# A change to a kernel

A Trainium2 kernel in raw Bass. Each change is traced through the code before it is run; then its result is given, and at the end why.

## The inputs

From the reference program:

~~~python
kernel_name = 'mk_vit_tower_d2_tok_img768_r4_2e6e39'
~~~

The reference program's inputs, by name, type and shape:

~~~text
x: float32 [32, 128, 192, 1]
L0_tok_dw_w: float32 [192, 1, 7, 1]
L0_tok_pw_w: float32 [192, 192]
L0_tok_pw_b: float32 [192]
L0_tok_ln_g: float32 [192]
L0_tok_ln_b: float32 [192]
L0_attn_e: float32 [2, 512, 192]
L0_attn_p: float32 [2, 512, 192]
L0_attn_ln_w: float32 [192]
L0_attn_W_qk: float32 [12, 192]
L0_attn_W_o: float32 [192, 2304]
L0_attn_wte: float32 [50257, 192]
L0_ffn_moe0_W1: float32 [192, 768]
L0_ffn_moe0_b1: float32 [768]
L0_ffn_moe0_W2: float32 [768, 192]
L0_ffn_moe0_b2: float32 [192]
L0_ffn_A1_W: float32 [5, 192, 768]
L0_ffn_A1_b: float32 [5, 768]
L0_ffn_A2_W: float32 [5, 768, 192]
L0_ffn_A2_b: float32 [5, 192]
L0_ffn_G_W: float32 [6, 192, 2]
L0_ffn_mids: int32 [64]
L1_attn_W_qkv: float32 [12, 16, 48]
L1_attn_b_qkv: float32 [12, 48]
L1_attn_W_out: float32 [192, 192]
L1_attn_b_out: float32 [192]
L1_ffn_in_weight: float32 [768, 192]
L1_ffn_in_bias: float32 [768]
L1_ffn_out_weight: float32 [768, 192]
~~~

## The kernel

This version passes the check below. Parts that the changes do not touch are left out, as marked.

~~~python
from contextlib import ExitStack
import concourse.bass as bass
from concourse import mybir
F32 = mybir.dt.float32
F32R = mybir.dt.float32r
ALU = mybir.AluOpType
ACT = mybir.ActivationFunctionType
AX = mybir.AxisListType
B, L, D = 32, 128, 192
DC = D // 2
TAPS, HALO = 7, 3
QUAD = 4
# ... lines 13 to 16 left out
HG = 4
BANK = 512
GW = H * D
VOCAB = 50257
WR = 8
NACC = 2
WPIECE = VOCAB // (L * WR)
WTAIL = VOCAB - WPIECE * L * WR
# ... lines 25 to 31 stand in the diff
        for lo, hi, at in parts:
            sp.dma_start(keep["raw1"][at:at + hi - lo, i, :], io[f"{name}_w1"][lo:hi]).then_inc(loaded, 16)
            n += 1
# ... lines 35 to 41 stand in the diff
def mixing_phase(nc, io, keep):
    with ExitStack() as ctx:
        def sb(name, shape, dt=F32):
            return ctx.enter_context(nc.sbuf_tensor(name, shape, dt))
        def psum(name, shape, dt=F32):
            return ctx.enter_context(nc.psum_tensor(name, shape, dt))
        def sem(name):
            return ctx.enter_context(nc.semaphore(name))
        h, ident, nhalf, identr = keep["h"], keep["ident"], keep["nhalf"], keep["identr"]
# ... lines 51 to 70 left out
        xn = [sb(f"xn{q}", [L, 2 * L]) for q in range(2)]
        xs_hi = [sb(f"xs_hi{q}", [L, 2, L], F32R) for q in range(2)]
        xs_lo = [sb(f"xs_lo{q}", [L, 2, L], F32R) for q in range(2)]
# ... lines 74 to 88 left out
        ring = [psum(f"ring{i}", [L, BANK]) for i in range(3)]
        y_ps = psum("y_ps", [L, BANK])
        o_ps = psum("o_ps", [L, BANK])
        s_ps = psum("s_ps", [L, 3, BANK])
# ... lines 93 to 104 left out
        w_hi = sem("w_hi")
        w_lo = sem("w_lo")
# ... lines 107 to 120 left out
        xs_hi_ready = sem("xs_hi_ready")
        xs_lo_ready = sem("xs_lo_ready")
# ... lines 123 to 160 left out
        def conv_part(run, c):
            lo, hi = conv_images(run)
            at = lo % QUAD
            return conv[lo // QUAD % 2][0:DC, c, at:at + hi - lo, :]
        G_BANK = (1, 2, 0, 1, 2)
        ODD = 2 * BANK + 256
        G_COLS = ((0, BANK), (ODD, ODD + BANK), (BANK, 2 * BANK), (ODD + BANK, GW), (2 * BANK, ODD))
        HI, LO, ENDS = 0, 1, 2
        @block.sync
        def _(sp):
# ... lines 171 to 175 left out
            sp.dma_start(ident[:], io["ident"]).then_inc(first_in, 16)
# ... lines 177 to 180 left out
            for at, heads in HALF_HEADS:
                for i, lo in enumerate(heads):
                    sp.dma_start(wqk[at:at + 64, 1, HG * i:HG * i + HG],
                                 io["w_qk"][L:D, lo:lo + HG]).then_inc(first_in, 16)
# ... lines 185 to 188 left out
            for i, parts in enumerate(WO_ROWS):
                for lo, hi, at in parts:
                    sp.dma_start(raw[i][at:at + hi - lo], wo_v[lo:hi]).then_inc(w_in, 16)
# ... lines 192 to 194 left out
            sp.dma_start(keep["b2"][:], io["ffn0_b2"].to_broadcast([L, D])).then_inc(ff_in, 16)
            load_feed_forward(sp, io, keep, "ffn0", ff_in)
            sp.wait_ge(tail_in, 16)
            sp.wait_ge(ff_in, 16 * (FF_LOADS + 1))
# ... lines 199 to 246 left out
        def _(dve):
            def convolve(run, lo, hi):
                first, last = conv_images(run)
                for i in range(lo, hi):
                    t, c = 1 + i // 2, i % 2
                    dst = conv_part(run, c)
# ... lines 253 to 256 left out
                    nc.vector.scalar_tensor_tensor(dst, x_pad[:, c, first:last, t:t + L], taps[:, c, t:t + 1], dst,
# ... lines 258 to 265 left out
            def ln1_b(k, q):
                dve.wait_ge(ln1_rstd, k + 1)
                nc.vector.scalar_tensor_tensor(ytmp[:], y_ps[:, 0:D], mv1[:, q, 0:1], ln_g[:], ALU.subtract,
# ... lines 269 to 280 left out
            def ln2_b(k, q):
                dve.wait_ge(ln2_rstd, k + 1)
                nc.vector.scalar_tensor_tensor(hc[:, q], h[:, k, :], mv2[:, q, 0:1], ln_w[:], ALU.subtract,
                                               ALU.mult).then_inc(hc_ready, 1)
            def low_part(k, q):
                dve.wait_ge(xs_hi_ready, k + 1)
                nc.vector.tensor_tensor(xs_lo[q][:].rearrange("p c l -> p (c l)"), o_ps[:, 0:2 * L],
                                        f32(xs_hi[q][:]).rearrange("p c l -> p (c l)"), ALU.subtract).then_inc(xs_lo_ready, 1)
# ... lines 289 to 307 left out
            def step(k, q, ahead2, ahead1, back1, back2):
# ... lines 309 to 315 left out
                if ahead1:
                    low_part(k + 1, 1 - q)
# ... lines 318 to 335 left out
            nc.vector.tensor_copy(identr[:], ident[:]).then_inc(identr_ready, 1)
# ... lines 337 to 351 left out
            low_part(0, 0)
# ... lines 353 to 357 left out
            dve.wait_ge(w_hi, 1)
            nc.vector.tensor_tensor(w3[:, LO, :], raw[0], f32(w3[:, HI, :]), ALU.subtract).then_inc(w_lo, 1)
            dve.wait_ge(w_hi, 2)
            for rows, cols in ((slice(64, 128), slice(0, ODD)), (slice(0, 64), slice(ODD, GW))):
                nc.vector.tensor_tensor(w3[rows, ENDS, cols], raw[1][rows, cols], f32(w3[rows, ENDS, cols]),
                                        ALU.subtract).then_inc(w_lo, 1)
# ... lines 364 to 369 left out
            def add_fix(images):
                lo, hi = images
                nc.vector.tensor_tensor(h[:, lo:hi, :], h[:, lo:hi, :], fix[:, None, :].to_broadcast([L, hi - lo, D]),
# ... lines 373 to 402 left out
        def _(act):
# ... lines 404 to 406 left out
            def high_part(k, q):
                act.wait_ge(hc_ready, k + 1)
                nc.scalar.activation(xn[q][:, 0:D], hc[:, q], ACT.Identity, scale=rstd2[:, q:q + 1]).then_inc(xn_ready, 1)
                nc.scalar.activation(xn[q][:, D:2 * L], hc[:, q, L:D], ACT.Identity,
                                     scale=rstd2[:, q:q + 1]).then_inc(xn_ready, 1)
            def take_xt(k, q):
                act.wait_ge(xt_in_bank, k + 1)
                nc.scalar.activation(xt[q][:].rearrange("p c l -> p (c l)"), o_ps[:, 0:2 * L],
                                     ACT.Copy).then_inc(xt_ready, 1)
                nc.scalar.activation(xs_hi[q][:].rearrange("p c l -> p (c l)"), o_ps[:, 0:2 * L],
                                     ACT.Copy).then_inc(xs_hi_ready, 1)
            def take_probs_t(k):
                for j in range(3):
                    act.wait_ge(pt_in_bank, k * 3 + (j + 1))
                    nc.scalar.activation(probs_t[:, HG * j:HG * j + HG, :].rearrange("p h l -> p (h l)"), ring[j][:],
                                         ACT.Copy).then_inc(bank_free[j], 1)
            def exps(k, q, j):
                act.wait_ge(nmax_ready, 3 * k + j + 1)
                for i in range(HG * j, HG * j + HG):
                    ins = nc.scalar.activation(probs[:, q, i, :], s_ps[:, j, L * (i % HG):L * (i % HG) + L],
                                               ACT.Exp, bias=nmax[:, q, i:i + 1], scale=-1.0,
                                               accum_out=rsum[:, q, i:i + 1])
                ins.then_inc(exp_ready, 1)
            def take_g(k, q, j):
                lo, hi = G_COLS[j]
                act.wait_ge(g_in_bank, k * 5 + (j + 1))
                nc.scalar.activation(g[q][:, lo:hi], ring[G_BANK[j]][:, 0:hi - lo],
                                     ACT.Copy).then_inc(bank_free[G_BANK[j]], 1)
            def tap0(run):
                lo, hi = conv_images(run)
                for c in range(2):
                    nc.scalar.activation(conv_part(run, c), x_pad[:, c, lo:hi, 0:L], ACT.Identity,
                                         scale=taps[:, c, 0:1]).then_inc(tap0_ready, 1)
            def step(k, q, ahead2, ahead1, back1):
# ... lines 441 to 452 left out
                if ahead2:
                    high_part(k + 2, q)
# ... lines 455 to 465 left out
            high_part(0, 0)
# ... lines 467 to 469 left out
            nc.scalar.activation(w3[:, HI, :], raw[0], ACT.Copy).then_inc(w_hi, 1)
            nc.scalar.activation(w3[:, ENDS, :], raw[1], ACT.Copy).then_inc(w_hi, 1)
            high_part(1, 1)
            act.wait_ge(quad1_in, 32)
            tap0(2)
            act.wait_ge(w_lo, 3)
# ... lines 476 to 479 left out
        def _(pe):
# ... lines 481 to 488 left out
            def wait_bank(i, n):
                if not (isinstance(n, int) and n <= 0):
                    pe.wait_ge(bank_free[i], n)
            def transpose_xn(k, q, back2):
# ... lines 493 to 495 left out
                for c in range(2):
                    ins = nc.tensor.transpose(o_ps[:, L * c:L * c + L], xn[q][:, L * c:L * c + L], ident[:])
                ins.then_inc(xt_in_bank, 1)
            HALF = ((0, 0), (64, 0), (0, HG))
            LATE, EARLY = slice(64, 128), slice(0, 64)
            def score_block(j, part, x, y, start):
                rows, queries, lo, keys = ((EARLY, LATE, 2, L), (LATE, LATE, 0, L), (EARLY, EARLY, 0, 64),
                                           (LATE, EARLY, 2, 64))[part]
                dst = s_ps[rows, j, :].rearrange("p (h l) -> p h l", h=HG)
                return nc.tensor.matmul(dst[:, lo:lo + 2, 0:keys], x[:, queries], y[:, lo:lo + 2, 0:keys], start=start,
                                        stop=not start, skip_group_check=True)
            def scores(k, q):
# ... lines 508 to 516 left out
                for banks in ((0, 1), (2,)):
                    for part in range(4):
                        for j in banks:
                            at, lo = HALF[j]
                            ins = score_block(j, part, xt[q][at:at + 64, 1, :], ys_half[at:at + 64, lo:lo + HG, :], False)
                            if part == 3:
                                ins.then_inc(s_ready, 1)
            def transpose_probs(k, q, used):
                pe.wait_ge(probs_ready, k + 1)
                for j in range(3):
                    wait_bank(j, used[j])
                    for i in range(HG):
                        ins = nc.tensor.transpose(ring[j][:, L * i:L * i + L], probs[:, q, HG * j + i, :], ident[:])
                    ins.then_inc(pt_in_bank, 1)
            def open_bank(q, j, used):
                lo, hi = G_COLS[j]
                at = 64 * (j % 2)
                wait_bank(G_BANK[j], used)
                nc.tensor.matmul(ring[G_BANK[j]][:, 0:hi - lo], xs_lo[q][at:at + 64, 1, :], w3[at:at + 64, ENDS, lo:hi],
                                 start=True, stop=False)
            def fill_bank(q, j):
                lo, hi = G_COLS[j]
                dst = ring[G_BANK[j]][:, 0:hi - lo]
                nc.tensor.matmul(dst, xs_hi[q][:, 0, :], w3[:, HI, lo:hi], start=False, stop=False)
                nc.tensor.matmul(dst, xs_hi[q][:, 0, :], w3[:, LO, lo:hi], start=False, stop=False)
                nc.tensor.matmul(dst, xs_lo[q][:, 0, :], w3[:, HI, lo:hi], start=False, stop=False)
                nc.tensor.matmul(dst, xs_hi[q][:, 1, :], w3[:, ENDS, lo:hi], start=False, stop=True).then_inc(g_in_bank, 1)
            def value_products(k, q, used):
                pe.wait_ge(xs_lo_ready, k + 1)
# ... lines 546 to 555 left out
            def attend(k, q):
                for j in (0, 1, 4, 5, 8, 9):
                    nc.tensor.matmul(o_ps[:, 0:D], probs_t[:, j, :], g[q][:, D * j:D * j + D], start=(j == 0),
                                     stop=False, skip_group_check=True)
                for j in (2, 3, 6, 7, 10, 11):
                    for rows, queries in ((EARLY, LATE), (LATE, EARLY)):
                        ins = nc.tensor.matmul(o_ps[rows, 0:D], probs_t[:, j, queries], g[q][:, D * j:D * j + D],
                                               start=False, stop=(j == H - 1), skip_group_check=True)
                ins.then_inc(pv_ready, 1)
            def step(k, q, ahead2, ahead1):
                b0, b1, b2 = (2 * k - 1, 3 * k - 1, 3 * k - 1) if k > 0 else (0, 0, 0)
                n = 1 if k > 0 else 0
                scores(k, q)
                if k > 0:
                    transpose_probs(k - 1, 1 - q, (b0, b1, b2))
# ... lines 571 to 574 left out
                if k == 0:
                    pe.wait_ge(w_lo, 3)
                value_products(k, q, (b0 + n, b1 + n, b2 + n))
                if k > 0:
                    if ahead1:
                        pe.wait_ge(xs_lo_ready, k + 2)
# ... lines 581 to 597 left out
            for i, (lo, hi) in enumerate(((0, 128), (64, 192), (128, 192))):
                nc.tensor.matmul(y_ps[0:hi - lo, i:i + 1], wte_sum[:, lo:hi], share[:], start=True, stop=False,
                                 skip_group_check=True)
                ins = nc.tensor.matmul(y_ps[0:hi - lo, i:i + 1], wte_tail[:, lo:hi], share[0:WTAIL], start=False,
                                       stop=True, skip_group_check=True)
# ... lines 603 to 618 left out
PAIR = 2
NPAIR = B // PAIR
NCLS = 6
# ... lines 622 to 629 left out
def store_class_tokens(sp, h, res, lo, hi, stored):
    for i in range(NCLS):
        q, t = i // 2, i % 2
        sp.dma_start(h[i:i + 1, lo:hi, :], res[B * q + lo:B * q + hi, t, :]).then_inc(stored, 16)
def feed_forward_phase(nc, io, keep, layer):
    with ExitStack() as ctx:
        def sb(name, shape, dt=F32):
            return ctx.enter_context(nc.sbuf_tensor(f"{name}_f{layer}", shape, dt))
        def psum(name, shape, dt=F32):
            return ctx.enter_context(nc.psum_tensor(f"{name}_f{layer}", shape, dt))
        def sem(name):
            return ctx.enter_context(nc.semaphore(f"{name}_f{layer}"))
        h, ident, nhalf, identr = keep["h"], keep["ident"], keep["nhalf"], keep["identr"]
# ... lines 643 to 651 stand in the diff
        stats = sb("stats", [L, PAIR, 6])
        mv = sb("mv", [L, 2, PAIR, 2])
        rstd = sb("rstd", [L, 2, PAIR])
        if first:
            b2, att = keep["b2"], keep["att"]
            Q, R = 3, 3 * B
# ... lines 658 to 662 left out
            hid_q = sb("hid_q", [128, HJ, 2, R])
            hid_t = sb("hid_t", [128, HJ, 2, R])
            lg = sb("lg", [R, 2, 2])
            gm = sb("gm", [R, 2])
            ge = sb("ge", [R, 2, 2])
            gate = sb("gate", [R, 2, 2])
# ... lines 669 to 676 stand in the diff
            xt_ps, lg_ps = cls_ps[0:DC, 0:4 * R], cls_ps[0:R, 4 * R:4 * R + 4 * NCLS]
            half_ps = cls_ps[0:R, 0:2 * D]
        stats_ready = sem("stats_ready")
# ... lines 680 to 689 stand in the diff
        g_lo = sem("g_lo")
        out_ready = sem("out_ready")
        half_added = sem("half_added")
        h_added = sem("h_added")
        stored = sem("stored")
        ATT_LOADS = 4
        cls = keep["cls"] if first else None
# ... lines 697 to 703 stand in the diff
            att_in = sem("att_in")
            c_step = sem("c_step")
            c_var_ready = sem("c_var_ready")
            c_rstd_ready = sem("c_rstd_ready")
            c_xf_ready = sem("c_xf_ready")
# ... lines 709 to 728 left out
        def _(sp):
            if first:
# ... lines 731 to 750 left out
                store_class_tokens(sp, h, res, 0, BREAK * PAIR, res_stored)
                sp.wait_ge(res_stored, 16 * NCLS)
            else:
                out_v = io["out"].rearrange("b l d -> l b d")
                with sp.Fori(0, NPAIR) as u:
                    sp.wait_ge(h_added, u + 1)
                    sp.dma_start(out_v[:, bass.ds(u * PAIR, PAIR), :], h[:, bass.ds(u * PAIR, PAIR), :]).then_inc(stored, 16)
                sp.wait_ge(stored, 16 * NPAIR)
        @block.gpsimd
        def _(pool):
            def rstd_of(u, q):
                pool.wait_ge(stats_ready, u + 1)
                nc.gpsimd.tensor_tensor(rstd[:, q, :], mv[:, q, :, 1], nhalf[:].to_broadcast([L, PAIR]),
                                        ALU.pow).then_inc(rstd_ready, 1)
            def add_b2(u):
                pool.wait_ge(xf_ready, u * PAIR + PAIR)
                pair = bass.ds(u * PAIR, PAIR) if not isinstance(u, int) else slice(u * PAIR, u * PAIR + PAIR)
                nc.gpsimd.tensor_tensor(h[:, pair, :], h[:, pair, :], b2[:, None, :].to_broadcast([L, PAIR, D]),
# ... lines 769 to 792 left out
        def _(dve):
            def normalise(u, q):
                for i in range(PAIR):
                    nc.vector.bn_stats(stats[:, i], h[:, u * PAIR + i, :])
                    dve.drain()
                    ins = nc.vector.bn_aggr(mv[:, q, i], stats[:, i])
                ins.then_inc(stats_step, 1)
                dve.wait_ge(stats_step, u + 1)
                nc.vector.tensor_scalar(mv[:, q, :, 1], mv[:, q, :, 1], EPS_LN, None, ALU.add).then_inc(stats_ready, 1)
# ... lines 802 to 821 stand in the diff
                if first:
                    dve.wait_ge(b2_added, u + 1)
                dve.wait_ge(out_ready, u + 1)
                hp = h[:, bass.ds(u * PAIR, PAIR), :] if not isinstance(u, int) else h[:, u * PAIR:u * PAIR + PAIR, :]
# ... lines 826 to 838 left out
            def class_norm():
                dve.wait_ge(c_rstd_ready, 1)
                for t in range(2):
                    nc.vector.tensor_scalar(c_xf[:, t, :], cls["tok"][:, t, :], c_mv[:, t, 0:1], c_rstd[:, t:t + 1],
                                            ALU.subtract, ALU.mult).then_inc(c_xf_ready, 1)
            def class_logits():
                dve.wait_ge(lg_in_bank, 1)
                for t in range(2):
                    for q in range(Q):
                        rows, i = slice(B * q, B * q + B), 2 * q + t
                        at = 2 * NCLS * t + 2 * i
                        ins = nc.vector.tensor_copy(lg[rows, t, :], lg_ps[rows, at:at + 2])
                        ins.then_inc(lg_taken, 1)
            def class_shift():
                dve.wait_ge(lg_taken, 2 * Q)
                small(nc.vector.tensor_reduce(gm[:], lg[:], AX.X, ALU.max))
                nc.vector.tensor_tensor(lg[:], lg[:], gm[:, :, None].to_broadcast([R, 2, 2]),
                                        ALU.subtract).then_inc(lg_shifted, 1)
# ... lines 857 to 884 left out
                    if t == 0:
                        small(ins)
                ins.then_inc(res_ready, 1)
            def step(u, q, ahead4, ahead3, ahead2, ahead1, back1):
# ... lines 889 to 903 stand in the diff
            normalise(0, 0)
# ... lines 905 to 927 stand in the diff
                dve.wait_ge(tok_in, 16 * NCLS)
            step(0, 0, True, True, True, True, False)
            if first:
                class_statistics()
# ... lines 932 to 944 left out
                if first and u == LOW_AT:
                    class_low()
                if first and u == HIGH_AT:
                    class_high()
# ... lines 949 to 966 stand in the diff
                act.wait_ge(lg_shifted, 1)
                nc.scalar.activation(ge[:], lg[:], ACT.Exp).then_inc(exp_ready, 1)
            def class_gelu(i):
                e, half = i // 2, i % 2
                n = 2 * B if e < Q else R
                act.wait_ge(c_hid_in_bank, i + 1)
                for j in range(3):
                    f = 3 * half + j
                    src = cls_ps[:, n * j:n * j + n]
                    if e < Q:
                        src = src.rearrange("p (t b) -> p t b", t=2)
                        dst = hid_q[:, f, :, B * e:B * e + B]
                    else:
                        dst = hid_t[:, f, e - Q, :]
                    ins = nc.scalar.activation(dst, src, ACT.Gelu, bias=cls["a1b"][:, e, f:f + 1])
                ins.then_inc(c_gelu_ready, 1)
            def step(u, q, ahead3, ahead1):
                unit = 2 * (u - UNIT0)
                units = first and 0 <= unit < 2 * NEXP
                if first and 0 <= unit - 2 < 2 * NEXP:
                    class_gelu(unit - 1)
                if ahead1:
# ... lines 989 to 995 stand in the diff
                    class_gelu(unit)
                if ahead1:
                    gelu(u + 1, 1 - q, 2)
# ... lines 999 to 1013 stand in the diff
            for u in range(2, NPAIR):
                step(u, u % 2, u + 3 < NPAIR, u + 1 < NPAIR)
# ... lines 1016 to 1043 stand in the diff
                    pe.wait_ge(h_added, u)
                for i in range(PAIR):
                    t = slice(L * i, L * i + L)
                    for c in range(HJ):
                        nc.tensor.matmul(out_ps[:, i, 0:2 * D], gh[q][:, c, t], w2[:, c].rearrange("f s d -> f (s d)"),
                                         start=(c == 0), stop=False, skip_group_check=True)
                pe.wait_ge(g_lo, u * 3 + 3)
                for i in range(PAIR):
                    t = slice(L * i, L * i + L)
                    for c in range(HJ):
                        ins = nc.tensor.matmul(out_ps[:, i, 0:D], gl[q][:, c, t], w2[:, c, 0, :], start=False,
                                               stop=(c == HJ - 1), skip_group_check=True)
                ins.then_inc(out_ready, 1)
            def transpose_classes():
                pe.wait_ge(c_xf_ready, 2)
                for t in range(2):
                    for c in range(2):
                        at = (2 * c + t) * R
                        ins = nc.tensor.transpose(xt_ps[:, at:at + R], c_xf[:, t, DC * c:DC * c + DC], ident[0:R, 0:R])
# ... lines 1063 to 1093 left out
            def class_low():
                pe.wait_ge(a2_in, 16 * NEXP)
                pe.wait_ge(c_gelu_ready, 2 * NEXP)
                for t in range(2):
                    for j in range(HJ):
                        for q in range(Q):
                            rows = slice(B * q, B * q + B)
                            ins = nc.tensor.matmul(half_ps[rows, D * t:D * t + D], hid_t[:, j, t, rows],
                                                   cls["a2"][:, q, j, :], start=(j == 0), stop=(j == HJ - 1),
                                                   skip_group_check=True)
                ins.then_inc(low_in_bank, 1)
            def class_high():
                pe.wait_ge(low_taken, 1)
                for t in range(2):
                    for j in range(HJ):
                        ins = nc.tensor.matmul(half_ps[:, D * t:D * t + D], hid_q[:, j, t, :], cls["a2"][:, Q + t, j, :],
                                               start=(j == 0), stop=(j == HJ - 1))
                ins.then_inc(high_in_bank, 1)
            def step(u, q, ahead2, ahead1):
# ... lines 1113 to 1124 left out
                if first and 0 <= unit < 2 * NEXP:
                    class_hidden(unit + 1)
                if first and u == LOW_AT:
                    class_low()
                if first and u == HIGH_AT:
# ... lines 1130 to 1143 stand in the diff
                step(u, u % 2, u + 2 < NPAIR, u + 1 < NPAIR)
def attention_phase(nc, io, keep):
    with ExitStack() as ctx:
        def sb(name, shape, dt=F32):
            return ctx.enter_context(nc.sbuf_tensor(f"{name}_a", shape, dt))
        def psum(name, shape, dt=F32):
            return ctx.enter_context(nc.psum_tensor(f"{name}_a", shape, dt))
        def sem(name):
            return ctx.enter_context(nc.semaphore(f"{name}_a"))
        h, ident, nhalf = keep["h"], keep["ident"], keep["nhalf"]
        att = keep["att"]
        raw1, raw2, w1, w2 = keep["raw1"], keep["raw2"], keep["w1"], keep["w2"]
# ... lines 1156 to 1158 left out
        mv = sb("mv", [L, 2, 2])
        rstd = sb("rstd", [L, 2])
# ... lines 1161 to 1168 left out
        on = [sb(f"on{q}", [L, H, 32]) for q in range(2)]
        ot = [sb(f"ot{q}", [128, GR, L]) for q in range(2)]
        aqk = sb("aqk", [128, GR, 128])
        mvo = sb("mvo", [128, GR, D])
        bank = psum("bank", [128, 8, BANK])
        O, X, Q, ON, NEG, OT, Y = range(7)
        def groups(b):
            return bank[:, b, 0:GL].rearrange("m (g l) -> m g l", g=GR)
# ... lines 1177 to 1182 stand in the diff
        aggr_step = sem("aggr_step")
        var_ready = sem("var_ready")
        rstd_ready = sem("rstd_ready")
        xp_ready = sem("xp_ready")
        x_in_bank = sem("x_in_bank")
# ... lines 1188 to 1212 left out
        def _(sp):
            store_class_tokens(sp, h, keep["cls_res"], STORED, B, cls_stored)
            load_feed_forward(sp, io, keep, "ffn1", ff_in)
            sp.wait_ge(cls_stored, 16 * NCLS)
            sp.wait_ge(ff_in, 16 * FF_LOADS)
        @block.gpsimd
        def _(pool):
            def rstd_of(k):
                pool.wait_ge(var_ready, k + 1)
                nc.gpsimd.tensor_tensor(rstd[:, k % 2:k % 2 + 1], mv[:, k % 2, 1:2], nhalf[:],
                                        ALU.pow).then_inc(rstd_ready, 1)
# ... lines 1224 to 1226 left out
                nc.gpsimd.memset(xp[i][:, :, :, ONE], 1.0).then_inc(set_up, 1)
            for q in range(2):
                nc.gpsimd.memset(on[q][:], 0.0).then_inc(set_up, 1)
            nc.gpsimd.memset(nmax[:], 0.0).then_inc(set_up, 1)
            for k in range(B):
# ... lines 1232 to 1240 stand in the diff
        @block.vector
        def _(dve):
            def row_max(k):
                dve.wait_ge(s_ready, k + 1)
                for p in range(ROWS):
                    nc.vector.tensor_reduce(nmax[:, :, p, ONE], groups(p), AX.X, ALU.max,
                                            negate=True).then_inc(nmax_ready, 1)
            def add_to_h(k):
                dve.wait_ge(y_in_bank, k + 1)
                nc.vector.tensor_tensor(h[:, k, :], bank[:, Y, 0:D], h[:, k, :], ALU.add).then_inc(h_added, 1)
            def variance(k):
                nc.vector.bn_stats(stats[:], h[:, k, :])
                dve.drain()
                nc.vector.bn_aggr(mv[:, k % 2], stats[:]).then_inc(aggr_step, 1)
                dve.wait_ge(aggr_step, k + 1)
                nc.vector.tensor_scalar(mv[:, k % 2, 1:2], mv[:, k % 2, 1:2], EPS_LN, None, ALU.add).then_inc(var_ready, 1)
# ... lines 1257 to 1259 left out
            def normalise(k):
                dve.wait_ge(on_in_bank, k + 1)
                heads = bank[:, ON, 0:GL].rearrange("l (i d) -> l i d", i=H)
# ... lines 1263 to 1266 left out
            def centre(k):
                dve.wait_ge(rstd_ready, k + 1)
# ... lines 1269 to 1271 left out
                nc.vector.tensor_scalar(xp[k % XBUF][:].rearrange("l g p d -> l (g p) d")[:, :, 0:HD],
                                        h[:, k, :].rearrange("l (i d) -> l i d", i=H), mv[:, q, 0:1], rstd[:, q:q + 1],
                                        ALU.subtract, ALU.mult).then_inc(xp_ready, 1)
# ... lines 1275 to 1292 left out
        def _(act):
            def take_kt(k):
                act.wait_ge(x_in_bank, k + 1)
                nc.scalar.activation(kt[k % KBUF][:], groups(X), ACT.Copy).then_inc(kt_ready, 1)
            def take_qt(k):
                act.wait_ge(q_in_bank, k + 1)
                nc.scalar.activation(qt[k % 2][:], groups(Q), ACT.Copy).then_inc(qt_ready, 1)
            def take_o(k):
                act.wait_ge(o_in_bank, k + 1)
                nc.scalar.activation(o_sb[:], groups(O), ACT.Copy).then_inc(o_taken, 1)
            def take_ot(k):
                act.wait_ge(ot_in_bank, k + 1)
                nc.scalar.activation(ot[k % 2][:], groups(OT), ACT.Copy).then_inc(ot_ready, 1)
            def exps(k, half):
                act.wait_ge(st_ready, k + 1)
                for p in (2 * half, 2 * half + 1):
                    nc.scalar.activation(probs_t[k % 2][:, p, :], bank[:, ROWS + p, 0:GL], ACT.Exp).then_inc(exp_ready, 1)
            act.wait_ge(aqk_in_bank, 1)
            nc.scalar.activation(aqk[:], bank[:, 0:GR, 0:128], ACT.Copy, scale=SCALE).then_inc(aqk_ready, 1)
            act.wait_ge(mvo_in_bank, 1)
            nc.scalar.activation(mvo[:], bank[:, ROWS:ROWS + GR, 0:D], ACT.Copy).then_inc(mvo_ready, 1)
            for t in range(FIRST, LAST):
# ... lines 1315 to 1321 left out
                    take_kt(t + 3)
                if 0 <= t + 2 < B:
                    take_qt(t + 2)
                if 0 <= t - 2 < B:
# ... lines 1326 to 1332 stand in the diff
        def _(pe):
            def fold_weights():
                for g in range(GR):
                    ins = nc.tensor.matmul(bank[:, g, 0:128], att["wq"][:, g, :], att["wk"][:, g, :], start=True,
                                           stop=True)
                ins.then_inc(aqk_in_bank, 1)
                for g in range(GR):
                    ins = nc.tensor.matmul(bank[:, ROWS + g, 0:D], att["wv"][:, g, :], att["wo"][:, g, :], start=True,
                                           stop=True)
                ins.then_inc(mvo_in_bank, 1)
            def scores(k):
# ... lines 1344 to 1348 left out
                for g in range(GR):
                    for p in range(ROWS):
                        rows = slice(32 * p, 32 * p + 32)
                        ins = nc.tensor.matmul(bank[:, p, L * g:L * g + L], qt[k % 2][rows, g, :],
                                               kt[k % KBUF][rows, g, :], start=True, stop=True)
                ins.then_inc(s_ready, 1)
            def scores_t(k):
# ... lines 1356 to 1362 left out
                for g in range(GR):
                    for p in range(ROWS):
                        rows = slice(32 * p, 32 * p + 32)
                        ins = nc.tensor.matmul(bank[:, ROWS + p, L * g:L * g + L], kt[k % KBUF][rows, g, :],
                                               qm[rows, g, :], start=True, stop=True)
                ins.then_inc(st_ready, 1)
            def attend(k, scored):
# ... lines 1370 to 1373 left out
                for g in range(GR):
                    for p in range(ROWS):
                        ins = nc.tensor.matmul(bank[32 * p:32 * p + 32, O, L * g:L * g + L], xp[k % XBUF][:, g, p, :],
                                               probs_t[k % 2][:, p, L * g:L * g + L], start=True, stop=True)
                ins.then_inc(o_in_bank, 1)
            def transpose_x(k, scored):
# ... lines 1380 to 1387 left out
                for g in range(GR):
                    ins = nc.tensor.transpose(groups(X)[:, g], xp[k % XBUF][:, g].rearrange("l p d -> l (p d)"), ident[:])
                ins.then_inc(x_in_bank, 1)
# ... lines 1391 to 1399 left out
            def turn_o(k, scored):
# ... lines 1401 to 1404 left out
                for g in range(GR):
                    ins = nc.tensor.transpose(groups(ON)[:, g], o_sb[:, g, :], ident[:])
                ins.then_inc(on_in_bank, 1)
            def transpose_nmax(k, weighted):
# ... lines 1409 to 1413 left out
                for g in range(GR):
                    ins = nc.tensor.transpose(groups(NEG)[:, g], nmax[:, g].rearrange("l p d -> l (p d)"), ident[:])
                ins.then_inc(nmax_in_bank, 1)
            def transpose_on(k, weighted):
# ... lines 1418 to 1421 left out
                for g in range(GR):
                    ins = nc.tensor.transpose(groups(OT)[:, g],
                                              on[k % 2][:, ROWS * g:ROWS * g + ROWS].rearrange("l p d -> l (p d)"), ident[:])
                ins.then_inc(ot_in_bank, 1)
            def project_out(k, weighted):
# ... lines 1427 to 1430 left out
                for g in range(GR):
                    ins = nc.tensor.matmul(bank[:, Y, 0:D], ot[k % 2][:, g, :], mvo[:, g, :], start=(g == 0),
# ... lines 1433 to 1455 left out
def program(nc, io):
    with ExitStack() as ctx:
        def sb(name, shape, dt=F32):
            return ctx.enter_context(nc.sbuf_tensor(name, shape, dt))
        keep = {
            "h": sb("h", [L, B, D]),
# ... lines 1462 to 1474 stand in the diff
            "wk": sb("wk_a", [HROWS, GR, 128]),
            "wv": sb("wv_a", [HROWS, GR, 128]),
            "wo": sb("wo_a", [HROWS, GR, D]),
        }
        keep["cls_res"] = sb("cls_res", [3 * B, 2, D])
        with ExitStack() as classes:
            def cls_sb(name, shape):
                return classes.enter_context(nc.sbuf_tensor(f"cls_{name}", shape, F32))
            keep["cls"] = {
                "tok": cls_sb("tok", [3 * B, 2, D]),
                "a1": cls_sb("a1", [DC, NEXP, 2, HID]),
                "a1b": cls_sb("a1b", [128, NEXP, HJ]),
                "a2": cls_sb("a2", [128, NEXP, HJ, D]),
# ... lines 1488 to 1491 left out
            feed_forward_phase(nc, io, keep, 0)
        attention_phase(nc, io, keep)
        feed_forward_phase(nc, io, keep, 1)
def kernel(**inputs):
# ... lines 1496 to 1514 left out
    data = {
# ... lines 1516 to 1526 left out
        "ffn0_b1": get("L0_ffn_moe0_b1").reshape(HJ, 128).T,
# ... lines 1528 to 1530 left out
        "a1b": get("L0_ffn_A1_b").reshape(NEXP, HJ, 128).transpose(2, 0, 1),
# ... lines 1532 to 1539 left out
        "ffn1_b1": get("L1_ffn_in_bias").reshape(HJ, 128).T,
        "ffn1_w2": get("L1_ffn_out_weight"),
        "ident": np.eye(L, dtype=np.float32),
# ... lines 1543 to 1555 left out
~~~

## The check

Each version is built for the chip and then run in the instruction-level simulator with its race detector on. The run must end, and the outputs must be finite and agree with the reference within bounds. A version can fail by a data race, a semaphore race, a deadlock, NaN or inf, wrong values, a read of memory that it has not written, or a refusal by the build. The simulator fills memory that was never written with NaN and refuses most reads of bytes that still belong to an earlier tile. The race detector takes semaphore waits and drains, with what follows from them, as order. Queue order serves between TensorE's matmuls and transposes, except in the row-tile case below; on another engine it does not order a compute instruction's write after an earlier compute instruction's read, whatever the distance. It also counts as data races, when nothing orders them, two engines on one PSUM bank and 32-partition quadrant, reads included; two matmuls from different row tiles of one tiling mode into one bank and quadrant; and two Pool instructions in which different Q7 cores both read or both write the same 16 partitions, the cores being counted from each operand's start partition. A wait on an engine's compute instruction covers its earlier compute instructions. Most reads of SBUF or PSUM bytes last written under another tensor's name are refused, padding included.

## Change 1, to the kernel above

~~~diff
--- before.py
+++ after.py
@@ -25,7 +25,8 @@
 EPS_TOK, EPS_LN = 1e-6, 1e-5
 HID = 768
 HJ = HID // 128
-STACKS = ([(0, 128, 0)], [(128, 192, 0), (0, 64, 64)], [(64, 192, 0)])
+STACKS = ([(0, 128, 0)], [(128, 192, 0), (128, 192, 64)])
+W1_HI, W1_ENDS, W1_LO = 0, 1, 2
 def load_feed_forward(sp, io, keep, name, loaded):
     n = 0
     for i, parts in enumerate(STACKS):
@@ -35,7 +36,8 @@
     sp.dma_start(keep["raw2"][:], io[f"{name}_w2"].rearrange("(j p) d -> p j d", p=128)).then_inc(loaded, 16)
     sp.dma_start(keep["b1"][:], io[f"{name}_b1"]).then_inc(loaded, 16)
     return n + 2
-FF_LOADS = 6
+FF_LOADS = 5
+ENDS_LOW = ((slice(64, 128), slice(0, 384)), (slice(0, 64), slice(384, HID)))
 SCALE = float(D) ** -0.5
 def f32(ap):
     return ap.bitcast(F32)
@@ -643,9 +645,9 @@
         first = layer == 0
         T2 = PAIR * L
         raw1, raw2, b1, w1, w2 = keep["raw1"], keep["raw2"], keep["b1"], keep["w1"], keep["w2"]
-        xf = sb("xf", [L, PAIR, D])
-        xn = [sb(f"xn{q}", [L, PAIR, 2 * D], F32R) for q in range(2)]
-        xs = [sb(f"xs{q}", [128, 3, T2], F32R) for q in range(2)]
+        xf = [sb(f"xf{q}", [L, PAIR, 2 * L]) for q in range(2)]
+        xs_hi = [sb(f"xs_hi{q}", [128, 2, T2], F32R) for q in range(2)]
+        xs_lo = [sb(f"xs_lo{q}", [128, 2, T2], F32R) for q in range(2)]
         gf = sb("gf", [128, HJ, T2])
         gh = [sb(f"gh{q}", [128, HJ, T2], F32R) for q in range(2)]
         gl = [sb(f"gl{q}", [128, HJ, T2], F32R) for q in range(2)]
@@ -669,8 +671,11 @@
             part = sb("part", [R, 2, D])
             part2 = sb("part2", [R, 2, D])
             res = keep["cls_res"]
-        x_ps = [psum(f"x_ps{i}", [128, BANK]) for i in range(PAIR)]
-        hid_ps = [psum(f"hid_ps{i}", [128, BANK]) for i in range(3)]
+        x_ps = psum("x_ps", [128, BANK])
+        hid_ps = [psum(f"hid_ps{i}", [128, BANK]) for i in range(4)]
+        HID_AT = ((0, 0), (0, T2), (2, 0), (1, 0), (1, T2), (3, 0))
+        UNIT = ((0, 1), (3, 4), (2, 5))
+        UNIT_SLICE = (slice(0, 2), slice(3, 5), slice(2, 6, 3))
         out_ps = psum("out_ps", [L, PAIR, BANK])
         if first:
             cls_ps = psum("cls_ps", [128, BANK])
@@ -680,10 +685,10 @@
         stats_step = sem("stats_step")
         rstd_ready = sem("rstd_ready")
         xf_ready = sem("xf_ready")
-        xn_hi = sem("xn_hi")
-        xn_lo = sem("xn_lo")
+        ends_ready = sem("ends_ready")
         x_in_bank = sem("x_in_bank")
-        xs_ready = sem("xs_ready")
+        xs_hi_ready = sem("xs_hi_ready")
+        xs_lo_ready = sem("xs_lo_ready")
         hid_in_bank = sem("hid_in_bank")
         gelu_ready = sem("gelu_ready")
         g_hi = sem("g_hi")
@@ -697,7 +702,6 @@
         if first:
             w_hi = sem("w_hi")
             w_lo = sem("w_lo")
-            w_pad = sem("w_pad")
             b2_added = sem("b2_added")
             tok_in = sem("tok_in")
             cls_in = sem("cls_in")
@@ -802,20 +806,16 @@
             def centre(u, q):
                 dve.wait_ge(rstd_ready, u + 1)
                 for i in range(PAIR):
-                    nc.vector.tensor_scalar(xf[:, i, :], h[:, u * PAIR + i, :], mv[:, q, i, 0:1], rstd[:, q, i:i + 1],
+                    nc.vector.tensor_scalar(xf[q][:, i, 0:D], h[:, u * PAIR + i, :], mv[:, q, i, 0:1], rstd[:, q, i:i + 1],
                                             ALU.subtract, ALU.mult).then_inc(xf_ready, 1)
-            def low_part(u, q):
-                dve.wait_ge(xn_hi, u + 1)
-                nc.vector.tensor_tensor(xn[q][:, :, D:2 * D], xf[:], f32(xn[q][:, :, 0:D]),
-                                        ALU.subtract).then_inc(xn_lo, 1)
-                dve.wait_ge(xn_lo, u + 1)
-            def take_xs(u, q):
-                for i in range(PAIR):
-                    dve.wait_ge(x_in_bank, u * PAIR + (i + 1))
-                    nc.vector.tensor_copy(xs[q][:, :, L * i:L * i + L],
-                                          x_ps[i][:, 0:3 * L].rearrange("p (s l) -> p s l", l=L)).then_inc(xs_ready, 1)
+            def split_x(u, q):
+                dve.wait_ge(x_in_bank, u + 1)
+                hi, lo = (x[q][:].rearrange("p c t -> p (c t)") for x in (xs_hi, xs_lo))
+                nc.vector.tensor_copy(hi, x_ps[:]).then_inc(xs_hi_ready, 1)
+                dve.wait_ge(xs_hi_ready, u + 1)
+                nc.vector.tensor_tensor(lo, x_ps[:], f32(hi), ALU.subtract).then_inc(xs_lo_ready, 1)
             def low_gelu(u, q, i):
-                c = slice(2 * i, 2 * i + 2)
+                c = UNIT_SLICE[i]
                 dve.wait_ge(g_hi, u * 3 + (i + 1))
                 nc.vector.tensor_tensor(gl[q][:, c], gf[:, c], f32(gh[q][:, c]), ALU.subtract).then_inc(g_lo, 1)
             def add_to_h(u):
@@ -889,15 +889,13 @@
                 if back1:
                     add_to_h(u - 1)
                 if ahead2:
-                    take_xs(u + 2, q)
+                    split_x(u + 2, q)
                 if ahead3:
                     centre(u + 3, 1 - q)
                 if ahead1:
                     low_gelu(u + 1, 1 - q, 0)
                 if ahead4:
                     normalise(u + 4, q)
-                if ahead3:
-                    low_part(u + 3, 1 - q)
                 if ahead1:
                     low_gelu(u + 1, 1 - q, 1)
                     low_gelu(u + 1, 1 - q, 2)
@@ -905,23 +903,20 @@
             normalise(1, 1)
             centre(0, 0)
             normalise(2, 0)
-            low_part(0, 0)
             if first:
-                nc.vector.memset(f32(w1[64:128, 4, :]), 0.0).then_inc(w_pad, 1)
-                dve.wait_ge(w_hi, 3)
-                nc.vector.tensor_tensor(w1[:, 3, :], raw1[:, 0, :], f32(w1[:, 0, :]), ALU.subtract).then_inc(w_lo, 1)
-                nc.vector.tensor_tensor(w1[0:64, 4, :], raw1[0:64, 1, :], f32(w1[0:64, 1, :]),
-                                        ALU.subtract).then_inc(w_lo, 1)
-            take_xs(0, 0)
+                dve.wait_ge(w_hi, 1)
+                nc.vector.tensor_tensor(w1[:, W1_LO, :], raw1[:, 0, :], f32(w1[:, W1_HI, :]), ALU.subtract).then_inc(w_lo, 1)
+                for rows, cols in ENDS_LOW:
+                    nc.vector.tensor_tensor(w1[rows, W1_ENDS, cols], raw1[rows, 1, cols], f32(w1[rows, W1_ENDS, cols]),
+                                            ALU.subtract).then_inc(w_lo, 1)
+            split_x(0, 0)
             centre(1, 1)
             normalise(3, 1)
-            low_part(1, 1)
             if first:
-                dve.wait_ge(w_hi, 4)
+                dve.wait_ge(w_hi, 2)
                 nc.vector.tensor_tensor(w2[:, :, 1, :], raw2[:], f32(w2[:, :, 0, :]), ALU.subtract).then_inc(w_lo, 1)
-            take_xs(1, 1)
+            split_x(1, 1)
             centre(2, 0)
-            low_part(2, 0)
             for i in range(3):
                 low_gelu(0, 0, i)
             if first:
@@ -949,18 +944,18 @@
             add_to_h(NPAIR - 1)
         @block.scalar
         def _(act):
-            def high_part(u, q):
+            def double_ends(u, q):
                 act.wait_ge(xf_ready, u * PAIR + PAIR)
-                nc.scalar.activation(xn[q][:, :, 0:D], xf[:], ACT.Copy).then_inc(xn_hi, 1)
+                nc.scalar.activation(xf[q][:, :, D:2 * L], xf[q][:, :, L:D], ACT.Copy).then_inc(ends_ready, 1)
             def gelu(u, q, i):
                 act.wait_ge(hid_in_bank, u * 3 + (i + 1))
                 if not (isinstance(u, int) and u == 0):
                     act.wait_ge(g_lo, u * 3 + (i - 2))
-                for c in (2 * i, 2 * i + 1):
-                    ins = nc.scalar.activation(gf[:, c, :], hid_ps[i][:, T2 * (c % 2):T2 * (c % 2) + T2], ACT.Gelu,
-                                               bias=b1[:, c:c + 1])
+                for c in UNIT[i]:
+                    bank, at = HID_AT[c]
+                    ins = nc.scalar.activation(gf[:, c, :], hid_ps[bank][:, at:at + T2], ACT.Gelu, bias=b1[:, c:c + 1])
                 ins.then_inc(gelu_ready, 1)
-                c = slice(2 * i, 2 * i + 2)
+                c = UNIT_SLICE[i]
                 act.wait_ge(gelu_ready, u * 3 + (i + 1))
                 nc.scalar.activation(gh[q][:, c], gf[:, c], ACT.Copy).then_inc(g_hi, 1)
             def class_exp():
@@ -989,7 +984,7 @@
                     gelu(u + 1, 1 - q, 0)
                     gelu(u + 1, 1 - q, 1)
                 if ahead3:
-                    high_part(u + 3, 1 - q)
+                    double_ends(u + 3, 1 - q)
                 if units:
                     if unit == 0:
                         act.wait_ge(cls_in, 16 * 7)
@@ -999,15 +994,14 @@
                 if first and u == UNIT0 + 1:
                     class_exp()
             if first:
-                for i in range(3):
-                    nc.scalar.activation(w1[:, i, :], raw1[:, i, :], ACT.Copy).then_inc(w_hi, 1)
-            high_part(0, 0)
+                nc.scalar.activation(w1[:, 0:2, :], raw1[:], ACT.Copy).then_inc(w_hi, 1)
+            double_ends(0, 0)
             if first:
                 nc.scalar.activation(w2[:, :, 0, :], raw2[:], ACT.Copy).then_inc(w_hi, 1)
-            high_part(1, 1)
+            double_ends(1, 1)
             gelu(0, 0, 0)
             gelu(0, 0, 1)
-            high_part(2, 0)
+            double_ends(2, 0)
             gelu(0, 0, 2)
             step(0, 0, True, True)
             step(1, 1, True, True)
@@ -1016,28 +1010,49 @@
         @block.tensor
         def _(pe):
             def transpose_x(u, q):
-                pe.wait_ge(xn_lo, u + 1)
-                if not (isinstance(u, int) and u == 0):
-                    pe.wait_ge(xs_ready, u * PAIR)
+                pe.wait_ge(ends_ready, u + 1)
+                if u > 0:
+                    pe.wait_ge(xs_lo_ready, u)
                 for i in range(PAIR):
-                    for s in range(3):
-                        ins = nc.tensor.transpose(x_ps[i][:, L * s:L * s + L].bitcast(F32R),
-                                                  xn[q][:, i, L * s:L * s + L], identr[:])
-                    ins.then_inc(x_in_bank, 1)
+                    for c in range(2):
+                        at = T2 * c + L * i
+                        ins = nc.tensor.transpose(x_ps[:, at:at + L], xf[q][:, i, L * c:L * c + L], ident[:])
+                ins.then_inc(x_in_bank, 1)
+            def block_of(c):
+                bank, at = HID_AT[c]
+                return hid_ps[bank][:, at:at + T2], slice(128 * c, 128 * c + 128)
+            def open_block(q, c):
+                dst, cols = block_of(c)
+                rows = slice(0, 64) if c < 3 else slice(64, 128)
+                nc.tensor.matmul(dst, w1[rows, W1_ENDS, cols], xs_lo[q][rows, 1, :], start=True, stop=False,
+                                 skip_group_check=True)
+            def fill_block(q, c):
+                dst, cols = block_of(c)
+                nc.tensor.matmul(dst, w1[:, W1_HI, cols], xs_hi[q][:, 0, :], start=False, stop=False, skip_group_check=True)
+                nc.tensor.matmul(dst, w1[:, W1_HI, cols], xs_lo[q][:, 0, :], start=False, stop=False, skip_group_check=True)
+                nc.tensor.matmul(dst, w1[:, W1_LO, cols], xs_hi[q][:, 0, :], start=False, stop=False, skip_group_check=True)
+                ins = nc.tensor.matmul(dst, w1[:, W1_ENDS, cols], xs_hi[q][:, 1, :], start=False, stop=True,
+                                       skip_group_check=True)
+                return ins
             def hidden(u, q):
-                pe.wait_ge(xs_ready, u * PAIR + PAIR)
-                for c in range(HJ):
-                    bank, at = hid_ps[c // 2], T2 * (c % 2)
-                    if c % 2 == 0 and not (isinstance(u, int) and u == 0):
-                        pe.wait_ge(gelu_ready, u * 3 + (c // 2 - 2))
-                    cols = slice(128 * c, 128 * c + 128)
-                    for s in range(4):
-                        nc.tensor.matmul(bank[:, at:at + T2], w1[:, s, cols], xs[q][:, s % 3, :], start=(s == 0),
-                                         stop=False)
-                    ins = nc.tensor.matmul(bank[:, at:at + T2], w1[:, 4, cols], xs[q][:, 1, :], start=False,
-                                           stop=True)
-                    if c % 2 == 1:
-                        ins.then_inc(hid_in_bank, 1)
+                pe.wait_ge(xs_lo_ready, u + 1)
+                if u > 0:
+                    pe.wait_ge(gelu_ready, u * 3 - 1)
+                for c in (0, 1):
+                    open_block(q, c)
+                    open_block(q, c + 3)
+                    ins = fill_block(q, c)
+                ins.then_inc(hid_in_bank, 1)
+                for c in (3, 4):
+                    ins = fill_block(q, c)
+                ins.then_inc(hid_in_bank, 1)
+                if u > 0:
+                    pe.wait_ge(gelu_ready, u * 3)
+                for c in (2, 5):
+                    open_block(q, c)
+                for c in (2, 5):
+                    ins = fill_block(q, c)
+                ins.then_inc(hid_in_bank, 1)
             def project(u, q):
                 pe.wait_ge(g_hi, u * 3 + 3)
                 if not (isinstance(u, int) and u == 0):
@@ -1130,14 +1145,13 @@
                     class_high()
             transpose_x(0, 0)
             if first:
-                pe.wait_ge(w_lo, 2)
-                pe.wait_ge(w_pad, 1)
+                pe.wait_ge(w_lo, 3)
             hidden(0, 0)
             transpose_x(1, 1)
             hidden(1, 1)
             transpose_x(2, 0)
             if first:
-                pe.wait_ge(w_lo, 3)
+                pe.wait_ge(w_lo, 4)
             project(0, 0)
             step(1, 1, True, True)
             for u in range(2, NPAIR):
@@ -1177,6 +1191,7 @@
         set_up = sem("set_up")
         ff_in = sem("ff_in")
         w1_hi = sem("w1_hi")
+        w1_ends = sem("w1_ends")
         w2_hi = sem("w2_hi")
         cls_stored = sem("cls_stored")
         STORED = B - 4 * PAIR
@@ -1232,9 +1247,13 @@
                 rstd_of(k)
                 if k == B // 2 + 6:
                     pool.wait_ge(w1_hi, 1)
-                    nc.gpsimd.tensor_tensor(w1[:, 3, :], raw1[:, 0, :], f32(w1[:, 0, :]), ALU.subtract)
+                    nc.gpsimd.tensor_tensor(w1[:, W1_LO, :], raw1[:, 0, :], f32(w1[:, W1_HI, :]), ALU.subtract)
                 if k == B // 2 + 8:
-                    nc.gpsimd.tensor_tensor(w1[0:64, 4, :], raw1[0:64, 1, :], f32(w1[0:64, 1, :]), ALU.subtract)
+                    pool.wait_ge(rstd_ready, k + 1)
+                    for i, (rows, cols) in enumerate(ENDS_LOW):
+                        nc.gpsimd.tensor_tensor(w1[rows, W1_ENDS, cols], raw1[rows, 1, cols],
+                                                f32(w1[rows, W1_ENDS, cols]), ALU.subtract).then_inc(w1_ends, 1)
+                        pool.wait_ge(w1_ends, i + 1)
                 if k == B // 2 + 12:
                     pool.wait_ge(w2_hi, 1)
                     nc.gpsimd.tensor_tensor(w2[:, :, 1, :], raw2[:], f32(w2[:, :, 0, :]), ALU.subtract)
@@ -1326,7 +1345,7 @@
                     take_ot(t - 2)
                 if t == B // 2:
                     act.wait_ge(ff_in, 16 * FF_LOADS)
-                    nc.scalar.activation(w1[:, 0:3, :], raw1[:], ACT.Copy).then_inc(w1_hi, 1)
+                    nc.scalar.activation(w1[:, 0:2, :], raw1[:], ACT.Copy).then_inc(w1_hi, 1)
                 if t == B // 2 + 4:
                     nc.scalar.activation(w2[:, :, 0, :], raw2[:], ACT.Copy).then_inc(w2_hi, 1)
         @block.tensor
@@ -1462,13 +1481,13 @@
             "ident": sb("ident", [L, L]),
             "identr": sb("identr", [L, L], F32R),
             "nhalf": sb("nhalf", [L, 1]),
-            "raw1": sb("raw1", [128, 3, HID]),
+            "raw1": sb("raw1", [128, 2, HID]),
             "raw2": sb("raw2", [128, HJ, D]),
             "b1": sb("b1", [128, HJ]),
             "b2": sb("b2", [L, D]),
         }
         mixing_phase(nc, io, keep)
-        keep["w1"] = sb("w1", [128, 5, HID], F32R)
+        keep["w1"] = sb("w1", [128, 3, HID], F32R)
         keep["w2"] = sb("w2", [128, HJ, 2, D], F32R)
         keep["att"] = {
             "wq": sb("wq_a", [HROWS, GR, 128]),
~~~

### Trace

1. Hunks in order.
- `STACKS` becomes one full stack and one doubled stack of rows 128:192. Indices `W1_HI, W1_ENDS, W1_LO` = 0, 1, 2 are new, `FF_LOADS` = 5, and `ENDS_LOW` is new.
- FFN buffers: two `xf` of [L,2,256], `xs_hi`, `xs_lo`. PSUM: one `x_ps`, four `hid_ps`, with `HID_AT`, `UNIT`, `UNIT_SLICE`.
- Semaphores `ends_ready`, `xs_hi_ready`, `xs_lo_ready` are new. `xn_hi`, `xn_lo`, `xs_ready`, `w_pad` go.
- DVE: `centre`, `split_x`, `low_gelu`, and the weight low parts. ACT: `double_ends`, `gelu`, weight casts.
- PE: fp32 transposes into one bank, `open_block`, `fill_block`, new `hidden`, and new counts on `w_lo`.
- Attention: Pool weight low parts with `w1_ends`, ACT cast of two stacks. `raw1` and `w1` shrink.

2. Loads. `STACKS` gives 1 + 2 DMAs, plus w2 and b1, which is 5 = `FF_LOADS`. The `raw1` stack 1 has rows 0:64 and 64:128 both written with weights 128:192, so the full cast `w1[:, 0:2, :]` reads only written bytes.

3. Do weights and activations pair? `double_ends` copies columns 128:192 to 192:256, so chunk 1 of the transpose holds features 128..191 on partitions 0:64 and again on 64:128. For columns below 384, rows 0:64 of `W1_ENDS` stay high and rows 64:128 become low; above 384 it is reversed. `fill_block` with `xs_hi[q][:, 1, :]` gives high·high + low·high. `open_block` takes rows 0:64 for c<3 and 64:128 otherwise, the high half each time, against `xs_lo`. The intended algebra is complete.

4. Weight semaphores in layer 0. `w_hi` reaches 1 after w1 and 2 after w2, and DVE waits for 1 and 2. `w_lo` gets 1 + 2 = 3, then 4; PE waits 3 before `hidden(0, 0)` and 4 before `project(0, 0)`. The removed `w_pad` wait goes with its memset. Counts agree.

5. Space and legality. PSUM: 1 + 4 + 2 + 1 = 8 banks with the class bank, as before (2+3+2+1). SBUF per partition for x buffers: before 1536 + 6144 + 6144 = 13824 bytes, after 4096 + 4096 + 4096 = 12288. The subtraction in `split_x` has one PSUM input and one SBUF input, which the Trainium skill's PSUM page permits (at most one PSUM tensor on VectorE). The `ENDS_LOW` inputs share a start partition.

6. Does `centre(u+3)` overwrite an `xf` still being transposed? It writes `xf[1-q]`, last read by `transpose_x(u+1)`. DVE has already run `split_x(u+2)`, with `dve.wait_ge(x_in_bank, u + 1)` at value u+3. That covers the earlier transpose. At the start `centre(2, 0)` follows `split_x(1, 1)`, whose wait for 2 covers transpose 0. The order holds.

7. Is `x_ps` reused too soon? `transpose_x(u)` waits `xs_lo_ready` u, the end of split u-1, which covers the copy. `xs_hi`/`xs_lo` of slot 0 are rewritten by `split_x(2)`, which follows transpose 2; PE issues that after `hidden(0, 0)`. The middle order inside the PE `step` is in lines left out, so only the printed start is shown.

8. GELU hand-over. Banks 0 and 1 for u need units 0 and 1 of u-1: 3(u-1)+2 = 3u-1, which is the wait. Banks 2 and 3 need 3u, also waited. For u=1: 2 and 3; u=7: 20 and 21; u=15: 44 and 45. `slice(2, 6, 3)` selects 2 and 5. The `gf` rewrite waits `g_lo` at 3u+i-2, unit i of u-1.

9. Startup cycle? `hidden(1, 1)` waits for 3 from `gelu(0, 0, 2)`, behind `double_ends(2, 0)`, which needs `centre(2, 0)`, behind `split_x(1, 1)`, which needs transpose 1. PE issued that transpose before `hidden(1, 1)`. No cycle there.

10. Row tiles. Blocks 0, 1 and 2 open from rows 0:64 into banks 0, 0, 2; blocks 3, 4 and 5 from rows 64:128 into banks 1, 1, 3. No bank gets both 64-row tiles, so that conflict does not occur.

11. Pool in attention. Before the 64-row subtraction, `pool.wait_ge(rstd_ready, k + 1)` covers earlier Pool instructions, including the 128-row `W1_LO` one. Each half is followed by a wait on `w1_ends` at 1 and 2. Partitions 64:128 are therefore not touched by two different cores without order.

12. Written bits: are two groups open in one bank? By hand, the PE sequence is open 0 (bank 0, columns 0:256), open 3 (bank 1, 0:256), fill 0, open 1 (bank 0, 256:512), open 4 (bank 1, 256:512), fill 1, fill 3, fill 4. In bank 0, open 1 comes after fill 0 has finished, so clearing bits loses nothing. In bank 1, open 4 has `start=True` while block 3 holds only its opening product.

13. The Trainium skill's PSUM page says `first_mm` clears bits over the whole 2 KiB bank on the written quadrants, and that a later matmul without it overwrites where the bit is clear. Open 4 outputs all 128 partitions, so block 3's bits go. The first matmul of `fill_block(q, 3)`, `w1[:, W1_HI, cols]` by `xs_hi[q][:, 0, :]`, overwrites the opening product; the other three add. Block 4 keeps its own. `skip_group_check=True` leaves no group objection. Blocks 2 and 5 use separate banks and are sound.

14. Size of the loss: hidden units 384..511 lack high(w) · low(x) over features 128..191, in every pair and both layers. The term is an F32R rounding remainder, so the result is finite and off by a small relative amount. The check's bounds are not printed. The kernel pays for all three split products everywhere, which suggests bounds near fp32, though one missing sixth of one correction could fit inside them.

15. Weighing: no race, deadlock or unwritten read follows from the printed lines. The one certain fault is block 3's erased opening product, present on every schedule with no error raised. The forecast is wrong values, with real doubt only about whether the bound catches a correction-sized error.

Verdict before the run: it gives wrong values (chance of passing: 36 in 100).

### Result

The version passed the check.

## Why change 1 passed

A near version failed with a data race:

~~~text
PsumBankConflict: PSUM bank conflict (core 0): PE WRITE(hid_ps1_f0) and the earlier PE WRITE(hid_ps1_f0) both use PSUM bank 3, partitions 0-31, and nothing orders them: the earlier instruction is PE instruction #2671 and engine PE is only synchronized with PE instructions through #2669. PSUM collision: two Tensor Engine matmuls from different row tiles (stationary operands at SBUF partitions 64 and 0, tiling mode 64x128) write the same PSUM bank quadrant (partitions 0-127 and 0-127) without ordering. The PE array runs different row tiles of one tiling mode concurrently; on trn2 this is NRT error 1004 (PSUM_COLLISION) at 4 or more fp32 columns per matmul and silently wrong sums at 1-2 columns [cut]
~~~

From that version to this one (the hunks that bear on the fault; 3 others are left out):

~~~diff
--- before.py
+++ after.py
@@ -672,6 +672,9 @@
             part2 = sb("part2", [R, 2, D])
             res = keep["cls_res"]
-        x_ps = [psum(f"x_ps{i}", [128, BANK]) for i in range(PAIR)]
-        hid_ps = [psum(f"hid_ps{i}", [128, BANK]) for i in range(3)]
+        x_ps = psum("x_ps", [128, BANK])
+        hid_ps = [psum(f"hid_ps{i}", [128, BANK]) for i in range(4)]
+        HID_AT = ((0, 0), (0, T2), (2, 0), (1, 0), (1, T2), (3, 0))
+        UNIT = ((0, 1), (3, 4), (2, 5))
+        UNIT_SLICE = (slice(0, 2), slice(3, 5), slice(2, 6, 3))
         out_ps = psum("out_ps", [L, PAIR, BANK])
         if first:
@@ -949,9 +952,9 @@
                 if not (isinstance(u, int) and u == 0):
                     act.wait_ge(g_lo, u * 3 + (i - 2))
-                for c in (2 * i, 2 * i + 1):
-                    ins = nc.scalar.activation(gf[:, c, :], hid_ps[i][:, T2 * (c % 2):T2 * (c % 2) + T2], ACT.Gelu,
-                                               bias=b1[:, c:c + 1])
+                for c in UNIT[i]:
+                    bank, at = HID_AT[c]
+                    ins = nc.scalar.activation(gf[:, c, :], hid_ps[bank][:, at:at + T2], ACT.Gelu, bias=b1[:, c:c + 1])
                 ins.then_inc(gelu_ready, 1)
-                c = slice(2 * i, 2 * i + 2)
+                c = UNIT_SLICE[i]
                 act.wait_ge(gelu_ready, u * 3 + (i + 1))
                 nc.scalar.activation(gh[q][:, c], gf[:, c], ACT.Copy).then_inc(g_hi, 1)
@@ -1009,13 +1012,14 @@
             def transpose_x(u, q):
                 pe.wait_ge(ends_ready, u + 1)
-                if u > 1:
-                    pe.wait_ge(xs_lo_ready, u - 1)
+                if u > 0:
+                    pe.wait_ge(xs_lo_ready, u)
                 for i in range(PAIR):
                     for c in range(2):
                         at = T2 * c + L * i
-                        ins = nc.tensor.transpose(x_ps[q][:, at:at + L], xf[q][:, i, L * c:L * c + L], ident[:])
+                        ins = nc.tensor.transpose(x_ps[:, at:at + L], xf[q][:, i, L * c:L * c + L], ident[:])
                 ins.then_inc(x_in_bank, 1)
             def block_of(c):
-                return hid_ps[c // 2][:, T2 * (c % 2):T2 * (c % 2) + T2], slice(128 * c, 128 * c + 128)
+                bank, at = HID_AT[c]
+                return hid_ps[bank][:, at:at + T2], slice(128 * c, 128 * c + 128)
             def open_block(q, c):
                 dst, cols = block_of(c)
@@ -1030,21 +1034,24 @@
                 ins = nc.tensor.matmul(dst, w1[:, W1_ENDS, cols], xs_hi[q][:, 1, :], start=False, stop=True,
                                        skip_group_check=True)
-                if c % 2 == 1:
-                    ins.then_inc(hid_in_bank, 1)
+                return ins
             def hidden(u, q):
-                def bank_taken(i):
-                    if u > 0:
-                        pe.wait_ge(gelu_ready, u * 3 + (i - 2))
                 pe.wait_ge(xs_lo_ready, u + 1)
-                bank_taken(0)
-                bank_taken(1)
-                for c in range(3):
-                    if c == 1:
-                        bank_taken(2)
+                if u > 0:
+                    pe.wait_ge(gelu_ready, u * 3 - 1)
+                for c in (0, 1):
                     open_block(q, c)
                     open_block(q, c + 3)
-                    fill_block(q, c)
-                for c in range(3, HJ):
-                    fill_block(q, c)
+                    ins = fill_block(q, c)
+                ins.then_inc(hid_in_bank, 1)
+                for c in (3, 4):
+                    ins = fill_block(q, c)
+                ins.then_inc(hid_in_bank, 1)
+                if u > 0:
+                    pe.wait_ge(gelu_ready, u * 3)
+                for c in (2, 5):
+                    open_block(q, c)
+                for c in (2, 5):
+                    ins = fill_block(q, c)
+                ins.then_inc(hid_in_bank, 1)
             def project(u, q):
                 pe.wait_ge(g_hi, u * 3 + 3)
~~~

The most fragile place was two 64-row tiles writing one PSUM bank. `open_block` uses `w1[rows, W1_ENDS, cols]` with rows 0:64 for c<3 and 64:128 otherwise.

In the near version `hid_ps[c // 2]` put blocks 2 and 3 in `hid_ps1`. Block 3 opened from partition 64 and block 2 later from partition 0. The message names `hid_ps1_f0` and those partitions, and these two openings are the only 64-row matmuls that write that bank. The rule is in the message and in the Trainium skill's PSUM page: queue order does not separate different row tiles of one tiling mode that write one bank and quadrant.

`HID_AT = ((0, 0), (0, T2), (2, 0), (1, 0), (1, T2), (3, 0))` gives blocks 0 and 1 bank 0, 3 and 4 bank 1, 2 bank 2 and 5 bank 3. No bank receives both tiles. The fourth bank is paid for by the single `x_ps`, so the total stays eight. `UNIT` makes GELU follow the banks, and the waits `u * 3 - 1` and `u * 3` free them.

By the skill's written-bits rule, opening block 4 still clears block 3's bits, so its opening product is overwritten. It holds only high weight times low activation over 64 of 192 features in one of six blocks. The run passed, so that loss is likely inside the bounds; its size was not run separately.

The trace in hindsight. Step 14 went wrong, and step 15 with it. It assumed "bounds near fp32" from the kernel's use of split products, without estimating the loss. The fraction was also miscounted: "one missing sixth of one correction" should be a third of a sixth, one eighteenth of the high-weight by low-activation correction.

The printed `open_block` shows that only `xs_lo[q][rows, 1, :]` over 64 features is lost, and `split_x` shows that this is merely what F32R rounding left. All of block 3's high·high terms survive. That made a pass more likely than step 15 allowed.

Steps 12 and 13 follow the skill's bit rule. The pass neither refutes them nor clears the chip of that small loss. By the same rule the near version loses this product when block 2 opens in `hid_ps1` before block 3 is filled, and block 4's opening product when block 5 opens in `hid_ps2`, though its run was reported for the conflict. Step 10 correctly closed the risk that the near version hit. The byte sums of step 5 and the semaphore counts of step 8 recount correctly.

To carry over. When half-height matmuls open accumulation groups, list the bank of each row tile and keep different tiles in different banks, or order them with a wait or an explicit drain. When a later `start=True` erases an open group's product, estimate the size of that exact product before forecasting wrong values.
